# A change to a kernel

A Trainium2 kernel in raw Bass. Each change is traced through the code before it is run; then its result is given, and at the end why.

## The inputs

From the reference program:

~~~python
kernel_name = 'mk_prb_d1_jaxref_r8_40f429'
~~~

The reference program's inputs, by name, type and shape:

~~~text
L0_attn_x: float32 [4, 512, 128]
L0_attn_Wq: float32 [128, 128]
L0_attn_bq: float32 [128]
L0_attn_Wk: float32 [128, 128]
L0_attn_bk: float32 [128]
L0_attn_Wv: float32 [128, 128]
L0_attn_bv: float32 [128]
L0_attn_Wo: float32 [128, 128]
L0_attn_bo: float32 [128]
L0_ffn_w_ln1: float32 [128]
L0_ffn_w_ln2: float32 [128]
L0_ffn_W_kvd: float32 [128, 32]
L0_ffn_W_qd: float32 [128, 32]
L0_ffn_W_ku: float32 [32, 64]
L0_ffn_W_qu: float32 [32, 64]
L0_ffn_W_vu: float32 [32, 128]
L0_ffn_W_ropeq: float32 [32, 64]
L0_ffn_W_ropek: float32 [128, 64]
L0_ffn_W_o: float32 [128, 128]
L0_ffn_Wg_s: float32 [128, 128]
L0_ffn_Wu_s: float32 [128, 128]
L0_ffn_Wd_s: float32 [128, 128]
L0_ffn_Wg_r: float32 [7, 128, 128]
L0_ffn_Wu_r: float32 [7, 128, 128]
L0_ffn_Wd_r: float32 [7, 128, 128]
L0_ffn_W_router: float32 [128, 7]
L0_ffn_routing_bias: float32 [7]
~~~

## The kernel

This version passes the check below. Parts that the changes do not touch are left out, as marked.

~~~python
from contextlib import ExitStack
import numpy as np
import concourse.bass as bass
from concourse import mybir
F32 = mybir.dt.float32
BF16 = mybir.dt.bfloat16
U32 = mybir.dt.uint32
ALU = mybir.AluOpType
ACT = mybir.ActivationFunctionType
AX = mybir.AxisListType
P = 128
B = 4
S = 512
D = 128
H = 16
HD = 8
HH = HD // 2
LAT = D // 4
NT = S // P
TILES = B * NT
CHUNK = 16
DIL = 3
PAIR = 2 * CHUNK
LPH_CHUNKS = -(-S // (DIL * CHUNK))
LPH_PAIRS = -(-LPH_CHUNKS // 2)
LOCAL_PAIRS = S // PAIR
PAIRS = LOCAL_PAIRS + DIL * LPH_PAIRS
SX = LPH_CHUNKS * CHUNK * DIL
X = H // 2
VX = 2 * HD + 2
ER = 7
NE = ER + 1
LN_EPS = 1e-5
RMS_EPS = 1e-5
SCALE = float(HD) ** -0.5
NEG = -1e30
TERMS = 6
STORES = ((slice(0, 3), slice(3, 5), slice(5, 6)), (slice(1, 6, 2), slice(0, 5, 4), slice(2, 3)))
SLOT = 64
SHIFT_ROW = TERMS * HD
STACK_ROWS = SHIFT_ROW + 2
FILL = SLOT - SHIFT_ROW
P_RING = 2
PT_RING = 1
KD_PARTS = 4
OUTPUT_AT = 3
WARM = {("WF",): 14, ("XT", 0, 1): 8, ("MA", 0, 0): 6}
def columns(widths):
    at, found = 0, {}
    for name, width in widths:
        found[name] = slice(at, at + width)
        at += width
    return found, at
WIDE, WIDE_END = columns([(n, D) for n in ("Wq", "Wk", "Wv", "Wo")] + [("W_ropek", H * HH), ("W_o", D), ("W_router", ER)]
                         + [(n, 1) for n in ("bq", "bk", "bv", "w_ln1", "w_ln2")])
LATS, LAT_END = columns([("W_kvd", D), ("W_qd", D), ("W_ku", H * HH), ("W_qu", H * HH), ("W_ropeq", H * HH),
                         ("W_vu", D)])
BANKS = {"A": 2, "B": 3, "M": 2}
def local_units():
    units = []
    for first in range(0, PAIRS, 8):
        pairs = range(first, min(first + 8, PAIRS))
        runs = []
        for n, p in enumerate(pairs):
# ... lines 65 to 78 left out
LUNITS = local_units()
NLU = len(LUNITS)
LOCAL_UNITS = LOCAL_PAIRS // 8
QUADS = -(-PAIRS // 4)
LOCAL_QUADS = LOCAL_PAIRS // 4
SEGMENTS = ((0, LOCAL_QUADS), (LOCAL_QUADS, QUADS))
def pair_tokens(pair):
    if pair < LOCAL_PAIRS:
        return PAIR * pair, 1, PAIR
    r, n = divmod(pair - LOCAL_PAIRS, LPH_PAIRS)
    return r + DIL * PAIR * n, DIL, min(PAIR, (LPH_CHUNKS - 2 * n) * CHUNK)
GROUP_ORDER = [0, 1, 2, 3]
LEAD = 2
def score_units():
    units = []
    for g in GROUP_ORDER:
        for i in reversed(range(NT)):
            n = S // ((i + 1) * P)
            units += [(i, list(range(h, min(h + n, 4 * g + 4)))) for h in range(4 * g, 4 * g + 4, n)]
    return units
UNITS = score_units()
PER_GROUP = len(UNITS) // (H // 4)
def exp_units(g, j):
    n = max(1, 512 // (S - j * P))
    return [list(range(h, h + n)) for h in range(4 * g, 4 * g + 4, n)]
SPREAD = {
    "scores": [(-0.425, 4.13)],
    "local": [(-0.415, 0.151), (0.682, 1.537), (1.566, 2.55), (2.462, 3.111)],
    "project": [(-0.241, 0.196), (0.2, 1.358), (1.405, 2.134)],
    "stacks": [(-0.922, -0.922), (0.514, 0.514), (1.48, 1.48), (2.141, 2.141)],
    "values": [(-2.253, -2.253), (0.262, 0.262), (1.367, 1.367), (3.099, 3.099)],
    "norm": [(1.467, 1.901), (2.152, 2.731), (3.484, 3.677), (4.411, 4.977)],
    "experts": [(3.974, 5.368)],
    "statistics": [(-1.535, -1.535)],
}
def merged(*parts):
    keyed = [(lo + (hi - lo) * (k + 0.5) / len(one), n, k, step)
             for n, (one, lo, hi) in enumerate(parts) for k, step in enumerate(one)]
    return [step for x in sorted(keyed, key=lambda x: x[:3]) for step in (x[3] if isinstance(x[3], list) else [x[3]])]
def plan():
    def project(b):
        return [("LN", b), ("XT", b, 0), ("LK", b), ("LQ", b)] + [("LV", b, n) for n in range(-(-QUADS // 4))] + [("XT", b, 1), ("MA", b, 0), ("MB", b, 0),
                ("MA", b, 1), ("MB", b, 1)]
    def scores():
        groups = [(b, g) for b in range(B) for g in GROUP_ORDER]
        found, shift, late = [], [], []
        for n in range(len(groups) + LEAD):
            here = groups[n] if n < len(groups) else None
            back = groups[n - LEAD] if n >= LEAD else None
            exps = [("E",) + back + (j, u) for j in range(NT) for u in range(len(exp_units(back[1], j)))] if back else []
            for k in range(PER_GROUP):
                unit = []
                if here:
                    unit.append(("S", here[0], PER_GROUP * GROUP_ORDER.index(here[1]) + k))
                if back:
                    unit.append(exps[k])
                found.append(unit + late + (shift if k == 1 else []))
                late = []
                if back and (k + 1 == PER_GROUP or exps[k + 1][3] != exps[k][3]):
                    late = [("PV",) + exps[k][1:4]]
                if back and k == OUTPUT_AT and n > LEAD:
                    done = groups[n - LEAD - 1]
                    found.append([("Y",) + done])
                    if done[1] == GROUP_ORDER[-1]:
                        found += [[("YT", done[0])], [("X1", done[0])]]
            shift = [("SHIFT",) + here] if here else []
        b = B - 1
        return found + [late, [("Y", b, GROUP_ORDER[-1])], [("YT", b)], [("X1", b)]]
    def norm(b):
        return [("R2", b), ("R3", b), ("X2T", b), ("ROUTE", b), ("PICK", b)]
    def local(b):
        steps = [("VD", b, 0)]
        for k in range(NLU + 1):
            if k < NLU:
                steps.append(("LS", b, k))
            if k == NLU - 1:
                steps += [("KD", b + 1, n) for n in range(KD_PARTS)] if b + 1 < B else [("WX",)]
            if k:
                steps.append(("LO", b, k - 1))
                if k == LOCAL_UNITS:
                    steps.append(("VD", b, 1))
            if k < NLU:
                steps += [("LR", b, k), ("PT", b, k)]
            if k:
                steps.append(("LT", b, k - 1))
        return steps + [("LW", b)]
    def experts(batches):
        moe = [(c, e) for c in batches for e in range(NE)]
        steps = []
        for n in range(len(moe) + 1):
            if n < len(moe):
                steps.append(("GU",) + moe[n])
            if n:
                steps.append(("DOWN",) + moe[n - 1])
        return steps
    first = project(0)
    lead = [step for step in first if step == ("XT", 0, 1) or step[0] in ("MA", "MB")]
    steps = first[:1] + [("WF",)] + lead + [("ST", 0)]
    steps += [step for step in first[1:] if step not in lead] + [("KD", 0, n) for n in range(KD_PARTS)]
    at = SPREAD
    lists = [(experts(range(B)), *at["experts"][0]), (scores(), *at["scores"][0])]
    for b in range(B):
        lists += [(local(b), *at["local"][b]),
                  (norm(b), *at["norm"][b]), ([("ST", b)] if b else [], *at["stacks"][b]),
                  ([("MV", b)], *at["values"][b])]
    for b in range(1, B):
        lists.append(([("STATS", 1)] * (b == 1) + project(b), *at["project"][b - 1]))
    lists.append(([("STATS", 0)], *at["statistics"][0]))
    steps += merged(*lists)
    at = {step: n for n, step in enumerate(steps)}
    assert all(at["PICK", b] < at["DOWN", b, 1] and at["X1", b] < at["R2", b] for b in range(B))
    return steps
def bank_uses(step):
    kind = step[0]
    if kind in ("S", "LS", "DOWN"):
        return [("A", step)]
    if kind == "E":
        return [("B", step)]
    if kind == "GU":
        return [("B", step + (m,)) for m in range(2)]
    if kind in ("WF", "XT", "LQ", "LK", "MA", "MB", "MV", "SHIFT", "Y", "YT", "X1", "LV", "PT", "LO", "LT", "LW",
                "X2T", "ROUTE"):
        return [("M", step)]
    return []
class Ring:
    def __init__(self, steps, name):
        uses = [use for step in steps for ring, use in bank_uses(step) if ring == name]
        self.bank = {use: n % BANKS[name] for n, use in enumerate(uses)}
        self.count = {use: n // BANKS[name] + 1 for n, use in enumerate(uses)}
def numbers(steps, kinds):
    return {s: n + 1 for n, s in enumerate([s for s in steps if s[0] in kinds])}
def as_bf16(a):
    bits = np.ascontiguousarray(a, np.float32).view(np.uint32).astype(np.uint64)
    return ((bits + 0x7FFF + ((bits >> 16) & 1)) >> 16).astype(np.uint16)
def halves(square):
    return np.tile(np.concatenate([square[0:SLOT], square[SLOT:]], axis=1), (2, 1))
# ... lines 215 to 235 left out
def build(nc, io, out):
    steps = plan()
# ... lines 238 to 246 left out
    with ExitStack() as ctx:
        def sb(name, shape, dt=F32):
            return ctx.enter_context(nc.sbuf_tensor(name, shape, dt))
        def psum(name, shape):
            return ctx.enter_context(nc.psum_tensor(name, shape, F32))
        def sem(name):
            return ctx.enter_context(nc.semaphore(name))
# ... lines 254 to 287 left out
        qT = sb("qT", [P, SX])
        kT = sb("kT", [P, SX])
        q_part = sb("q_part", [P, 2, PAIRS, PAIR])
        k_part = sb("k_part", [P, 2, PAIRS * CHUNK])
        head_mask = sb("head_mask", [P, X])
        k_diag = sb("k_diag", [P, 2, X, PAIRS * CHUNK])
# ... lines 294 to 302 left out
        rot = sb("rot", [P, 2, S])
        parts = sb("parts", [P, 2, 3, S], BF16)
        rest = sb("rest", [P, S])
        turned = [p_loc] + [rest] * (B - 1)
# ... lines 307 to 321 left out
        hid = [late[:, GATE0 + S * (n + 2):GATE0 + S * (n + 3)] for n in range(2)]
        weighted = [q_part[:, n].rearrange("p a n -> p (a n)")[:, 0:S].rearrange("p (i d) -> p i d", i=NT) for n in range(2)]
        rt = sb("rt", [P, 6, NT, 8])
        rt_idx = sb("rt_idx", [P, NT, 8], U32)
        rt_sum = sb("rt_sum", [P, 2, NT])
        expert_w = sb("expert_w", [P, TILES, 8])
        parts_dram = nc.dram_tensor("parts_dram", [2, 2, 2, SLOT, H // 2 * S], BF16, kind="Internal").ap()
        v_dram = nc.dram_tensor("v_dram", [B, P, X, QUADS, VX], F32, kind="Internal").ap()
        rows_dram = io["c_rows"].bitcast(BF16)
        x_in = [sem(f"x_in{b}") for b in range(B)]
        eye_in, masks_in, rope_in = sem("eye_in"), sem("masks_in"), sem("rope_in")
        wide_in, lat_in = sem("wide_in"), sem("lat_in")
        late_in = sem("late_in")
        experts_in = sem("experts_in")
        k_ones_in = [sem(f"k_ones_in{i}") for i in range(2)]
        k_diag_by_dve, k_diag_by_act = sem("k_diag_by_dve"), sem("k_diag_by_act")
        heads_in = sem("heads_in")
        k_part_ready, q_part_ready = sem("k_part_ready"), sem("q_part_ready")
        v_out, v_diag_in = sem("v_out"), sem("v_diag_in")
        v_zeroed, v_rows_set = sem("v_zeroed"), sem("v_rows_set")
        parts_out = [sem(f"parts_out{side}") for side in range(2)]
        rows_out = sem("rows_out")
        stacks_in = [sem(f"stacks_in{i}") for i in range(2)]
        shift_in = [sem(f"shift_in{g}") for g in range(H // 4)]
        out_done = sem("out_done")
        set_up = sem("set_up")
# ... lines 348 to 359 left out
        rot_ready = sem("rot_ready")
# ... lines 361 to 368 left out
        v_step, g_step = sem("v_step"), sem("g_step")
        def view(tile, *dims):
            return bass.AP(tile.tensor, tile.offset, [list(tile.ap[0])] + [list(d) for d in dims])
        def bank_of(use):
            ring, i, _ = where[use]
            return banks[ring][i]
        def p_of(n):
            return p_mla[(n - 1) % P_RING]
        def loc_no(step):
            return NLU * step[1] + step[2]
        def loc_step(kind, t):
            return (kind, t // NLU, t % NLU)
        def loc_rows(step):
            return min(P, PAIR * len(LUNITS[step[2]][0]))
        def loc_tiles(step):
            return -(-len(LUNITS[step[2]][0]) // 4)
        def wait_full(eng, use):
            ring, i, n = where[use]
            eng.wait_ge(full[ring][i], n)
        def wait_drained(eng, use):
            ring, i, n = where[use]
            eng.wait_ge(drained[ring][i], n)
        def wait_free(eng, use):
            ring, i, n = where[use]
            if n > 1:
                eng.wait_ge(drained[ring][i], n - 1)
        def full_by(ins, use):
            ins.then_inc(full[where[use][0]][where[use][1]], 1)
        def drained_by(ins, use):
            ins.then_inc(drained[where[use][0]][where[use][1]], 1)
        PV_PER_B = NT * (H // 4)
        STACK_IN = 16 * 2
        SHIFT_IN = 16 * 2
        block = ctx.enter_context(nc.Block())
        @block.sync
        def _(sp):
            xv = io["x"].rearrange("b (i p) d -> p b i d", p=P)
            def load_x(b):
                sp.dma_start(x[:, b * NT:(b + 1) * NT, :], xv[:, b]).then_inc(x_in[b], 16)
# ... lines 408 to 413 left out
            for b in range(1, B):
                load_x(b)
            sp.dma_start(on_all[:], io["on_all"].broadcast_to((P, D + ER))).then_inc(late_in, 16)
            sp.dma_start(expert_ids[:], io["c_experts"]).then_inc(late_in, 16)
            sp.dma_start(head_mask[:], io["c_heads"]).then_inc(heads_in, 16)
            for n in range(2):
                for side in range(2):
# ... lines 421 to 426 left out
            for step in steps:
# ... lines 428 to 432 left out
                if kind == "VD":
                    i0, i1 = SEGMENTS[step[2]]
                    sp.wait_ge(v_out, 16 * (b + 1))
                    if step[2]:
                        wait_full(sp, ("LO", b, LOCAL_UNITS - 1))
                    elif b:
                        wait_full(sp, ("LO", b - 1, NLU - 1))
                    else:
                        sp.wait_ge(v_zeroed, 1)
                    for g in range(X):
                        sp.dma_start(v_diag[CHUNK * g:CHUNK * g + CHUNK, g, :, 0:i1 - i0, :].rearrange("k q i c -> k q (i c)"),
                                     v_dram[b, :, g, i0:i1, :].rearrange("(q k) i c -> k q (i c)", k=CHUNK)).then_inc(v_diag_in, 16)
                if kind == "MB":
                    side = step[2]
                    if b >= 2:
                        sp.wait_ge(stacks_in[b % 2], STACK_IN * (b // 2))
                    for part in range(3):
# ... lines 450 to 455 left out
                        for hp in range(2):
                            to = parts_dram[b % 2, side, hp, 0:SHIFT_ROW, :].rearrange("(t d) (a n) -> (d a) t n", d=HD, n=S)
                            sp.dma_start(to[:, terms, :], parts[hp::2, side, part:part + 1, :]
                                         .broadcast_to((SLOT, nt, S))).then_inc(parts_out[side], 16)
                if kind == "ST":
                    if b >= 2:
# ... lines 462 to 464 left out
                    for side in range(2):
# ... lines 466 to 468 left out
                        sp.dma_start(dst[0:SLOT + SHIFT_ROW].rearrange("p a n -> p (a n)"),
                                     src[0:SLOT + SHIFT_ROW, :]).then_inc(stacks_in[b % 2], 16)
                if kind == "SHIFT":
                    _, b, g = step
# ... lines 473 to 477 left out
                if kind == "WX":
                    wait_full(sp, ("LS", B - 1, NLU - 1))
                    for n, name in enumerate(("Wg", "Wu", "Wd")):
                        sp.dma_start(w_exp[:, 0, n, :], io[name + "_s"]).then_inc(experts_in, 16)
# ... lines 482 to 488 left out
        def _(pool):
            own = [0]
            def link(ins):
                own[0] += 1
                ins.then_inc(g_step, 1)
                pool.wait_ge(g_step, own[0])
            def root(n, batches, rows=2):
                c = slice(batches[0] * NT, (batches[-1] + 1) * NT)
                pool.wait_ge(sqrt_in, n)
                nc.gpsimd.tensor_tensor(nrm[:, 6:6 + rows, c], nrm[:, 4:4 + rows, c], half[:, 0:rows, c],
                                        ALU.pow).then_inc(sqrt_out, 1)
                pool.wait_ge(sqrt_out, n)
            link(nc.gpsimd.memset(half[:], 0.5))
            link(nc.gpsimd.memset(k_part[:], 0.0))
            link(nc.gpsimd.memset(q_part[:], 0.0))
            nc.gpsimd.memset(v_rows[:], 1.0).then_inc(v_rows_set, 1)
            pool.wait_ge(v_rows_set, 1)
            root(1, range(1))
            nc.gpsimd.memset(pT_loc[:], 0.0).then_inc(pT_cleared, 1)
            pool.wait_ge(pT_cleared, 1)
            for step in steps:
                if step == ("STATS", 0):
                    root(2, range(1, B))
                if step[0] == "LN":
                    b = step[1]
                    tb = slice(b * NT, (b + 1) * NT)
                    pool.wait_ge(xn_ready, b + 1)
                    if b:
                        wait_full(pool, ("XT", b - 1, 1))
                        link(nc.gpsimd.tensor_tensor(xr[:], xn[:, tb, :],
                                                     nrm[:, 3, tb].unsqueeze(2).broadcast_to((P, NT, D)), ALU.mult))
                        pool.sem_inc(xr_ready, 1)
                    pool.wait_ge(late_in, 16 * 2)
                    link(nc.gpsimd.tensor_tensor(x[:, tb, :], x[:, tb, :],
                                                 bo_all.unsqueeze(1).broadcast_to((P, NT, D)), ALU.add))
                    pool.sem_inc(bias_added, 1)
                if step[0] == "LK":
                    b = step[1]
                    wait_drained(pool, step)
                    if b:
                        pool.wait_ge(k_diag_by_act, b * KD_PARTS)
                        pool.wait_ge(k_diag_by_dve, b * KD_PARTS)
                    else:
                        pool.wait_ge(tails_ready, 1)
                    for top in range(2):
                        rows = slice(SLOT * top, SLOT * top + SLOT)
                        for par in range(2):
                            to = k_part[rows, par ^ top]
                            n = LPH_PAIRS - (par if LPH_CHUNKS % 2 else 0)
                            link(nc.gpsimd.tensor_copy(to[:, 0:S // 2].rearrange("p (n k) -> p n k", k=CHUNK),
                                                       view(kT[rows, CHUNK * par:], (PAIR, LOCAL_PAIRS), (1, CHUNK))))
                            link(nc.gpsimd.tensor_copy(
                                view(to[:, S // 2:], (CHUNK * LPH_PAIRS, DIL), (CHUNK, n), (1, CHUNK)),
                                view(kT[rows, DIL * CHUNK * par:], (1, DIL), (DIL * PAIR, n), (DIL, CHUNK))))
                    pool.sem_inc(k_part_ready, 1)
                if step[0] == "KD":
                    _, b, n = step
                    if n == 0:
                        wait_drained(pool, ("LQ", b))
                        if b:
                            wait_full(pool, ("LS", b - 1, NLU - 1))
                    top, par = divmod(n, 2)
                    rows = slice(SLOT * top, SLOT * top + SLOT)
                    to, col = q_part[rows, par ^ top], CHUNK * par
                    m = LPH_PAIRS - (par if LPH_CHUNKS % 2 else 0)
                    link(nc.gpsimd.tensor_copy(view(to[:, 0:1, col:], (PAIR, LOCAL_PAIRS), (1, CHUNK)),
                                               view(qT[rows, CHUNK * par:], (PAIR, LOCAL_PAIRS), (1, CHUNK))))
                    nc.gpsimd.tensor_copy(
                        view(to[:, LOCAL_PAIRS:, col:], (PAIR * LPH_PAIRS, DIL), (PAIR, m), (1, CHUNK)),
                        view(qT[rows, DIL * CHUNK * par:], (1, DIL), (DIL * PAIR, m), (DIL, CHUNK))).then_inc(q_part_ready, 1)
                    pool.wait_ge(q_part_ready, KD_PARTS * b + n + 1)
                if step[0] == "R2":
                    b = step[1]
                    tb = slice(b * NT, (b + 1) * NT)
                    root(b + 3, [b], 1)
                    wait_drained(pool, ("X1", b))
                    wait_drained(pool, ("LW", b))
                    link(nc.gpsimd.tensor_tensor(x[:, tb, :], x[:, tb, :], x1[:], ALU.add))
                    pool.sem_inc(summed, 1)
                if step == ("MB", 0, 0):
                    pool.wait_ge(rounded[0], 1)
                    nc.gpsimd.tensor_tensor(rest[:], rot[:, 0, :], parts[:, 0, 0, :], ALU.subtract).then_inc(rest_ready, 1)
                    pool.wait_ge(rounded[0], 2)
                    pool.wait_ge(rest_ready, 1)
                    nc.gpsimd.tensor_tensor(parts[:, 0, 2, :], rest[:], parts[:, 0, 1, :],
                                            ALU.subtract).then_inc(split_ready, 1)
                    pool.wait_ge(split_ready, 1)
                if step[0] == "DOWN":
                    _, c, e = step
                    tb = slice(c * NT, (c + 1) * NT)
                    if e == 0:
                        pool.wait_ge(summed, c + 1)
                    wait_drained(pool, step)
                    link(nc.gpsimd.tensor_tensor(x[:, tb, :], x[:, tb, :], weighted[down_no[step] % 2], ALU.add))
                    pool.sem_inc(added, 1)
                if step[0] == "MB" and step[1] > 0:
                    _, b, side = step
                    n = 2 * b + side + 1
                    pool.wait_ge(rot_ready, n)
                    pool.wait_ge(split_ready, n - 1)
                    if side == 0:
                        pool.wait_ge(parts_out[0], 16 * 6 * b)
                        pool.wait_ge(parts_out[1], 16 * 6 * b)
                    whole = rot[:, side, :]
                    hi, mid, lo = (parts[:, side, t, :] for t in range(3))
                    link(nc.gpsimd.tensor_copy(hi, whole))
                    link(nc.gpsimd.tensor_tensor(rest[:], whole, hi, ALU.subtract))
                    link(nc.gpsimd.tensor_copy(mid, rest[:]))
                    nc.gpsimd.tensor_tensor(lo, rest[:], mid, ALU.subtract).then_inc(split_ready, 1)
                    pool.wait_ge(split_ready, n)
        @block.scalar
        def _(act):
            nc.scalar.memzero(v_diag[:].rearrange("p x q i c -> p (x q i c)")).then_inc(v_zeroed, 1)
            act.wait_ge(wide_in, 16)
            def drain(use, dst, src, bias=None, scale=None):
                wait_full(act, use)
                if bias is None and scale is None:
                    ins = nc.scalar.copy(dst, src)
                elif bias is None:
                    ins = nc.scalar.activation(dst, src, ACT.Copy, scale=scale)
                else:
                    ins = nc.scalar.activation(dst, src, ACT.Identity, bias=bias)
                drained_by(ins, use)
            for step in steps:
                kind, b = step[0], step[1] if len(step) > 1 else 0
                bank = bank_of(step) if step in where else None
                if kind == "XT":
                    dst = xrT[:, b, :] if step[2] else xnT[:, b % 2, 0:S]
                    drain(step, dst, bank[:], scale=cols[:, 3:4] if step[2] else None)
                elif kind == "LQ":
                    if b:
                        act.wait_ge(q_part_ready, KD_PARTS * b)
                    drain(step, qT[:, 0:S], bank[:], bias=cols[:, 0:1])
                elif kind == "LK":
                    if b:
                        act.wait_ge(k_part_ready, b)
                    drain(step, kT[:, 0:S], bank[:], bias=cols[:, 1:2])
                elif kind == "LV":
                    n = step[2]
                    if n == 0 and b:
                        act.wait_ge(v_out, 16 * b)
                    elif n == 0:
                        act.wait_ge(v_rows_set, 1)
                    i1 = min(4 * n + 4, QUADS)
                    rows = slice(0, PAIR * (PAIRS - 4 * (i1 - 1)) if i1 == QUADS and PAIRS % 4 else P)
                    drain(step, v_rows[rows, :, 4 * n:i1, 1:VX - 1].rearrange("p x i c -> p i x c"),
                          bank[rows, 0:D * (i1 - 4 * n)].rearrange("p (i x c) -> p i x c", x=X, c=2 * HD))
                elif kind == "KD":
                    _, b, n = step
                    if n == 0:
                        act.wait_ge(heads_in, 16)
                        act.wait_ge(k_part_ready, b + 1)
                        if b:
                            wait_full(act, ("LS", b - 1, NLU - 1))
                    x = KD_PARTS + n
                    nc.scalar.activation(k_diag[:, :, x, :], k_part[:], ACT.Copy,
                                         scale=head_mask[:, x:x + 1]).then_inc(k_diag_by_act, 1)
                elif kind == "MV":
                    if b >= 2:
                        act.wait_ge(pv_done, PV_PER_B * (b - 1))
                    if b < 2:
                        act.wait_ge(ones_set, 2)
                    drain(step, v_mla[:, b % 2, :, :, 0:HD], bank[:].rearrange("p (i h d) -> p i h d", i=NT, h=H))
                elif step == ("MB", 0, 0):
                    act.wait_ge(rot_ready, 1)
                    nc.scalar.copy(parts[:, 0, 0, :], rot[:, 0, :]).then_inc(rounded[0], 1)
                    act.wait_ge(rest_ready, 1)
                    nc.scalar.copy(parts[:, 0, 1, :], rest[:]).then_inc(rounded[0], 1)
# ... lines 657 to 713 left out
                elif kind == "DOWN":
# ... lines 715 to 719 left out
                    else:
                        wait_full(act, ("LS", B - 1, NLU - 1))
                    if e == 0:
                        act.wait_ge(picked, c + 1)
# ... lines 724 to 732 left out
        def _(dve):
            own = [0]
            def link(ins):
                own[0] += 1
                ins.then_inc(v_step, 1)
                dve.wait_ge(v_step, own[0])
            def begin_statistics(batches):
# ... lines 740 to 750 left out
                link(nc.vector.reciprocal(nrm[:, 2, c], nrm[:, 4, c]))
                nc.vector.tensor_tensor(nrm[:, 5, c], mv[:, c, 1], nrm[:, 2, c], ALU.mult).then_inc(sqrt_in, 1)
            def end_statistics(batches, n):
                c = slice(batches[0] * NT, (batches[-1] + 1) * NT)
                dve.wait_ge(sqrt_out, n)
                link(nc.vector.reciprocal(nrm[:, 2, c], nrm[:, 6, c]))
                link(nc.vector.tensor_scalar(nrm[:, 1, c], nrm[:, 7, c], RMS_EPS, None, ALU.add))
                link(nc.vector.reciprocal(nrm[:, 3, c], nrm[:, 1, c]))
# ... lines 759 to 766 left out
            for step in steps:
# ... lines 768 to 770 left out
                if step == ("LK", 0):
# ... lines 772 to 774 left out
                    nc.vector.tensor_scalar(qT[:, S:], attnT[:, S:], cols[:, 0:1], None,
                                            ALU.add).then_inc(tails_ready, 1)
                    nc.vector.memset(s_loc[:], 0.0).then_inc(ones_set, 1)
                    nc.vector.memset(v_mla[:, :, :, :, HD:], 1.0).then_inc(ones_set, 1)
# ... lines 779 to 800 left out
                elif kind == "LN":
# ... lines 802 to 808 left out
                    for t in range(b * NT, b * NT + NT):
                        last = nc.vector.tensor_scalar(xn[:, t, :], x[:, t, :], mv[:, t, 0:1], nrm[:, 2, t:t + 1],
                                                       ALU.subtract, ALU.mult)
                    last.then_inc(xn_ready, 1)
                elif kind in ("MA", "MB"):
                    side, which = step[2], int(kind == "MB")
                    if b and which == 0:
                        dve.wait_ge(split_ready, 2 * (b - 1) + side + 1)
                    if which and (b or side):
                        dve.wait_ge(rot_ready, 2 * b + side)
                    if which and b:
                        dve.wait_ge(split_ready, 2 * b + side)
                    dve.wait_ge(rope_in, 16)
                    wait_full(dve, step)
                    dst = turned[b][:] if which else rot[:, side, :]
                    drained_by(nc.vector.tensor_tensor(dst, bank[:], rope[:, which, :], ALU.mult), step)
                    if which:
                        wait_drained(dve, step)
                        nc.vector.tensor_tensor(rot[:, side, :], rot[:, side, :], turned[b][:], ALU.add).then_inc(rot_ready, 1)
                    if step == ("MB", 0, 1):
                        left = turned[0]
                        dve.wait_ge(rot_ready, 2)
                        nc.vector.tensor_copy(parts[:, 1, 0, :], rot[:, 1, :]).then_inc(rounded[1], 1)
                        dve.wait_ge(rounded[1], 1)
                        link(nc.vector.tensor_tensor(left[:], rot[:, 1, :], parts[:, 1, 0, :], ALU.subtract))
                        nc.vector.tensor_copy(parts[:, 1, 1, :], left[:]).then_inc(rounded[1], 1)
                        dve.wait_ge(rounded[1], 2)
                        dve.wait_ge(split_ready, 1)
                        nc.vector.tensor_tensor(parts[:, 1, 2, :], left[:], parts[:, 1, 1, :],
                                                ALU.subtract).then_inc(split_ready, 1)
                elif kind == "KD":
                    n = step[2]
                    if n == 0:
                        dve.wait_ge(heads_in, 16)
                        dve.wait_ge(k_part_ready, b + 1)
                        if b:
                            wait_full(dve, ("LS", b - 1, NLU - 1))
                    nc.vector.tensor_scalar(k_diag[:, :, n, :], k_part[:], head_mask[:, n:n + 1], None,
                                            ALU.mult).then_inc(k_diag_by_dve, 1)
                elif kind == "S":
                    i, heads = UNITS[step[2]]
                    w = (i + 1) * P
                    wait_full(dve, step)
                    src = bank[:, 0:w * len(heads)].rearrange("p (h k) -> p h k", k=w)
                    g, m = heads[0] // 4, heads[0] % 4
                    if i >= 2:
# ... lines 855 to 858 left out
                        drained_by(nc.vector.tensor_tensor_reduce(differences[:, 0:w], masked16[:, S - w:],
                                                                  bank[:, 0:w], -1.0, -NEG, ALU.add, ALU.min, dst), step)
                    else:
                        dst = neg_max[:, g, m:m + len(heads), i]
# ... lines 863 to 954 left out
                elif kind == "PICK":
# ... lines 956 to 970 left out
                    for n in range(2):
                        link(nc.vector.tensor_tensor(rt[:, 4 + n, :, :], rt[:, 0, :, n:n + 1].broadcast_to((P, NT, 8)),
                                                     expert_ids[:].unsqueeze(1).broadcast_to((P, NT, 8)), ALU.is_equal))
                        link(nc.vector.tensor_tensor(rt[:, 4 + n, :, :], rt[:, 4 + n, :, :],
                                                     rt[:, 2, :, n:n + 1].broadcast_to((P, NT, 8)), ALU.mult))
                    nc.vector.tensor_tensor(expert_w[:, tb, :], rt[:, 4, :, :], rt[:, 5, :, :], ALU.add).then_inc(picked, 1)
                    dve.wait_ge(picked, b + 1)
                elif kind == "GU":
# ... lines 979 to 992 left out
        def _(pe):
            pe.wait_ge(set_up, 1)
            pe.wait_ge(eye_in, 16)
            def half_of(h):
                return slice(SLOT * (h // 8), SLOT * (h // 8) + SLOT)
            def maxima_matmul(step, n):
                b, (i, heads) = step[1], UNITS[step[2]]
                h, w = heads[n], (i + 1) * P
                rows = slice(half_of(h).start, half_of(h).start + SHIFT_ROW)
                return nc.tensor.matmul(bank_of(step)[:, n * w:(n + 1) * w],
                                        q_stack[b % 2][rows, h % 8, i * P:(i + 1) * P],
                                        k_stack[b % 2][rows, h % 8, 0:w], start=n == 0, stop=i >= 2,
                                        skip_group_check=True)
            def maxima_mask(step, n, low):
                i, heads = UNITS[step[2]]
                w = (i + 1) * P
                return nc.tensor.matmul(bank_of(step)[:, (n + 1) * w - P + low * SLOT:(n + 1) * w],
                                        half_eye[half_of(heads[n]), low, :],
                                        half_causal[half_of(heads[n]), low, low * SLOT:], start=False, stop=True,
                                        skip_group_check=True)
            def exp_matmul(step, m):
                _, b, g, j, u = step
                h, w = exp_units(g, j)[u][m], S - j * P
                rows = slice(half_of(h).start, half_of(h).start + STACK_ROWS)
                nc.tensor.matmul(bank_of(step)[:, m * w:(m + 1) * w], k_stack[b % 2][rows, h % 8, j * P:(j + 1) * P],
                                 q_stack[b % 2][rows, h % 8, j * P:], start=m == 0, stop=False, skip_group_check=True)
            def exp_mask(step, m, low):
                _, b, g, j, u = step
                w = S - j * P
                return nc.tensor.matmul(bank_of(step)[:, m * w:m * w + SLOT * (low + 1)],
                                        half_eye[half_of(4 * g), low, :],
                                        half_causalT[half_of(4 * g), low, 0:SLOT * (low + 1)],
                                        start=False, stop=True, skip_group_check=True)
            for step in steps:
# ... lines 1027 to 1048 left out
                elif kind in ("LQ", "LK"):
                    pe.wait_ge(wide_in, 16)
                    wait_drained(pe, ("XT", b, 0))
                    full_by(nc.tensor.matmul(bank[:], w_attn[:, int(kind == "LK"), :], xnT[:, b % 2, 0:S], start=True,
                                             stop=True), step)
                elif kind in ("MA", "MB"):
                    wait_drained(pe, ("WF",))
                    wait_drained(pe, ("XT", b, 1))
                    full_by(nc.tensor.matmul(bank[:], w_mla[:, step[2], int(kind == "MB")].rearrange("p d a e -> p (d a e)"), xrT[:, b, :], start=True,
                                             stop=True), step)
                elif kind == "MV":
                    wait_drained(pe, ("XT", b, 1))
                    wait_drained(pe, ("WF",))
                    for i in range(NT):
                        last = nc.tensor.matmul(bank[:, i * D:(i + 1) * D], xrT[:, b, i * P:(i + 1) * P], w_mla_v[:],
                                                start=True, stop=True)
                    full_by(last, step)
                elif kind == "S":
                    if step[2] == 0:
                        pe.wait_ge(stacks_in[b % 2], STACK_IN * (b // 2 + 1))
                    if step not in waits_for_e:
                        for n in range(len(UNITS[step[2]][1])):
                            last = maxima_matmul(step, n)
# ... lines 1072 to 1130 left out
                elif kind == "LV":
                    for pair in range(16 * step[2], min(16 * step[2] + 16, PAIRS)):
                        first, stp, n = pair_tokens(pair)
                        j, c = pair % 4, D * (pair // 4 % 4)
                        last = nc.tensor.matmul(bank[PAIR * j:PAIR * j + n, c:c + D].rearrange("p (x g d) -> p x g d", x=X, g=2),
                                                xnT[:, b % 2, first:first + stp * (n - 1) + 1:stp],
                                                w_attn[:, 2, :].rearrange("p (g x d) -> p x g d", g=2, x=X),
                                                start=True, stop=True, skip_group_check=True)
                    full_by(last, step)
                elif kind == "LS":
                    if step[2] == 0:
                        pe.wait_ge(k_diag_by_dve, KD_PARTS * (b + 1))
                        pe.wait_ge(k_diag_by_act, KD_PARTS * (b + 1))
                        pe.wait_ge(q_part_ready, KD_PARTS * (b + 1))
                    pairs = LUNITS[step[2]][0]
                    for t in range(loc_tiles(step)):
                        for a in range(2):
                            for j, pair in enumerate(pairs[4 * t:4 * t + 4]):
                                c = 2 * P * t + P * a
                                last = nc.tensor.matmul(bank[PAIR * j:PAIR * j + PAIR, c:c + P], q_part[:, a, pair, :],
                                                        k_diag[:, a, :, CHUNK * pair:CHUNK * pair + CHUNK],
                                                        start=True, stop=True, skip_group_check=True)
                    full_by(last, step)
# ... lines 1154 to 1183 left out
                elif kind == "LW":
                    wait_drained(pe, ("LT", b, NLU - 1))
                    for i in range(NT):
                        last = nc.tensor.matmul(bank[:, i * D:(i + 1) * D], attnT[:, i * P:(i + 1) * P], w_attn[:, 3, :],
# ... lines 1188 to 1212 left out
_TURNED = ("Wq", "Wk", "Wv", "Wo", "W_kvd", "W_qd")
_NAMES = ["L0_attn_" + n for n in ("x", "Wq", "bq", "Wk", "bk", "Wv", "bv", "Wo", "bo")] + ["L0_ffn_" + n for n in (
    "w_ln1", "w_ln2", "W_kvd", "W_qd", "W_ku", "W_qu", "W_vu", "W_ropeq", "W_ropek", "W_o", "Wg_s", "Wu_s", "Wd_s",
    "Wg_r", "Wu_r", "Wd_r", "W_router", "routing_bias")]
def kernel(**inputs):
# ... lines 1218 to 1232 left out
    for name, a in laid.items():
        arrays[f"in_{name}"] = a
        io[name] = nc.dram_tensor(f"in_{name}", a.shape, _mybir.dt.from_np(a.dtype), kind="ExternalInput").ap()
    out = nc.dram_tensor("out_0", (B, S, D), _mybir.dt.float32, kind="ExternalOutput").ap()
# ... lines 1237 to 1240 left out
~~~

## The check

Each version is built for the chip and then run in the instruction-level simulator with its race detector on. The run must end, and the outputs must be finite and agree with the reference within bounds. A version can fail by a data race, a semaphore race, a deadlock, NaN or inf, wrong values, a read of memory that it has not written, or a refusal by the build. The simulator fills memory that was never written with NaN and refuses most reads of bytes that still belong to an earlier tile.

## Change 1, to the kernel above

~~~diff
--- before.py
+++ after.py
@@ -44,7 +44,7 @@
 PT_RING = 1
 KD_PARTS = 4
 OUTPUT_AT = 3
-WARM = {("WF",): 14, ("XT", 0, 1): 8, ("MA", 0, 0): 6}
+WARM = {("WF",): 6}
 def columns(widths):
     at, found = 0, {}
     for name, width in widths:
@@ -109,6 +109,7 @@
     "values": [(-2.253, -2.253), (0.262, 0.262), (1.367, 1.367), (3.099, 3.099)],
     "norm": [(1.467, 1.901), (2.152, 2.731), (3.484, 3.677), (4.411, 4.977)],
     "experts": [(3.974, 5.368)],
+    "spreads": [(0.3, 0.65), (1.57, 1.62), (2.47, 2.52)],
     "statistics": [(-1.535, -1.535)],
 }
 def merged(*parts):
@@ -151,8 +152,8 @@
         for k in range(NLU + 1):
             if k < NLU:
                 steps.append(("LS", b, k))
-            if k == NLU - 1:
-                steps += [("KD", b + 1, n) for n in range(KD_PARTS)] if b + 1 < B else [("WX",)]
+            if k == NLU - 1 and b + 1 == B:
+                steps.append(("WX",))
             if k:
                 steps.append(("LO", b, k - 1))
                 if k == LOCAL_UNITS:
@@ -162,6 +163,13 @@
             if k:
                 steps.append(("LT", b, k - 1))
         return steps + [("LW", b)]
+    def spreads(b):
+        steps = []
+        for k in range(NLU):
+            steps.append(("KU", b, k))
+            if k in (LOCAL_UNITS - 1, NLU - 1):
+                steps.append(("QD", b, int(k == NLU - 1)))
+        return steps
     def experts(batches):
         moe = [(c, e) for c in batches for e in range(NE)]
         steps = []
@@ -174,7 +182,8 @@
     first = project(0)
     lead = [step for step in first if step == ("XT", 0, 1) or step[0] in ("MA", "MB")]
     steps = first[:1] + [("WF",)] + lead + [("ST", 0)]
-    steps += [step for step in first[1:] if step not in lead] + [("KD", 0, n) for n in range(KD_PARTS)]
+    steps += [step for step in first[1:] if step not in lead]
+    steps += [("KD", 0, n) for n in range(KD_PARTS)] + [("QD", 0, n) for n in range(2)]
     at = SPREAD
     lists = [(experts(range(B)), *at["experts"][0]), (scores(), *at["scores"][0])]
     for b in range(B):
@@ -183,10 +192,15 @@
                   ([("MV", b)], *at["values"][b])]
     for b in range(1, B):
         lists.append(([("STATS", 1)] * (b == 1) + project(b), *at["project"][b - 1]))
+        lists.append((spreads(b), *at["spreads"][b - 1]))
     lists.append(([("STATS", 0)], *at["statistics"][0]))
     steps += merged(*lists)
     at = {step: n for n, step in enumerate(steps)}
     assert all(at["PICK", b] < at["DOWN", b, 1] and at["X1", b] < at["R2", b] for b in range(B))
+    assert all(at["LQ", b] < at["KU", b, 0] and at["LS", b - 1, k] < at["KU", b, k] < at["LS", b, k]
+               for b in range(1, B) for k in range(NLU))
+    assert all(at["LS", b - 1, (LOCAL_UNITS - 1, NLU - 1)[n]] < at["QD", b, n] < at["LS", b, (0, LOCAL_UNITS)[n]]
+               for b in range(1, B) for n in range(2))
     return steps
 def bank_uses(step):
     kind = step[0]
@@ -335,6 +349,7 @@
         experts_in = sem("experts_in")
         k_ones_in = [sem(f"k_ones_in{i}") for i in range(2)]
         k_diag_by_dve, k_diag_by_act = sem("k_diag_by_dve"), sem("k_diag_by_act")
+        k_diag_by_pool = sem("k_diag_by_pool")
         heads_in = sem("heads_in")
         k_part_ready, q_part_ready = sem("k_part_ready"), sem("q_part_ready")
         v_out, v_diag_in = sem("v_out"), sem("v_diag_in")
@@ -526,8 +541,10 @@
                     b = step[1]
                     wait_drained(pool, step)
                     if b:
-                        pool.wait_ge(k_diag_by_act, b * KD_PARTS)
-                        pool.wait_ge(k_diag_by_dve, b * KD_PARTS)
+                        pool.wait_ge(k_diag_by_act, KD_PARTS)
+                        pool.wait_ge(k_diag_by_dve, KD_PARTS)
+                        if b > 1:
+                            pool.wait_ge(k_diag_by_pool, NLU * (b - 1))
                     else:
                         pool.wait_ge(tails_ready, 1)
                     for top in range(2):
@@ -541,22 +558,43 @@
                                 view(to[:, S // 2:], (CHUNK * LPH_PAIRS, DIL), (CHUNK, n), (1, CHUNK)),
                                 view(kT[rows, DIL * CHUNK * par:], (1, DIL), (DIL * PAIR, n), (DIL, CHUNK))))
                     pool.sem_inc(k_part_ready, 1)
-                if step[0] == "KD":
-                    _, b, n = step
-                    if n == 0:
+                if step[0] == "KU":
+                    _, b, k = step
+                    wait_full(pool, ("LS", b - 1, k))
+                    if k == 0:
+                        pool.wait_ge(heads_in, 16)
+                        pool.wait_ge(k_part_ready, b + 1)
+                    pairs = LUNITS[k][0]
+                    c = slice(CHUNK * pairs[0], CHUNK * (pairs[-1] + 1))
+                    w = c.stop - c.start
+                    for a in range(2):
+                        ins = nc.gpsimd.tensor_tensor(k_diag[:, a, :, c],
+                                                      k_part[:, a, c].unsqueeze(1).broadcast_to((P, X, w)),
+                                                      head_mask[:].unsqueeze(2).broadcast_to((P, X, w)), ALU.mult)
+                        if a == 0:
+                            link(ins)
+                    ins.then_inc(k_diag_by_pool, 1)
+                    pool.wait_ge(k_diag_by_pool, NLU * (b - 1) + k + 1)
+                if step[0] == "QD":
+                    _, b, dilated = step
+                    if not dilated:
                         wait_drained(pool, ("LQ", b))
-                        if b:
-                            wait_full(pool, ("LS", b - 1, NLU - 1))
-                    top, par = divmod(n, 2)
-                    rows = slice(SLOT * top, SLOT * top + SLOT)
-                    to, col = q_part[rows, par ^ top], CHUNK * par
-                    m = LPH_PAIRS - (par if LPH_CHUNKS % 2 else 0)
-                    link(nc.gpsimd.tensor_copy(view(to[:, 0:1, col:], (PAIR, LOCAL_PAIRS), (1, CHUNK)),
-                                               view(qT[rows, CHUNK * par:], (PAIR, LOCAL_PAIRS), (1, CHUNK))))
-                    nc.gpsimd.tensor_copy(
-                        view(to[:, LOCAL_PAIRS:, col:], (PAIR * LPH_PAIRS, DIL), (PAIR, m), (1, CHUNK)),
-                        view(qT[rows, DIL * CHUNK * par:], (1, DIL), (DIL * PAIR, m), (DIL, CHUNK))).then_inc(q_part_ready, 1)
-                    pool.wait_ge(q_part_ready, KD_PARTS * b + n + 1)
+                    if b:
+                        wait_full(pool, ("LS", b - 1, NLU - 1 if dilated else LOCAL_UNITS - 1))
+                    for top in range(2):
+                        for par in range(2):
+                            rows = slice(SLOT * top, SLOT * top + SLOT)
+                            to, col = q_part[rows, par ^ top], CHUNK * par
+                            m = LPH_PAIRS - (par if LPH_CHUNKS % 2 else 0)
+                            if dilated:
+                                ins = nc.gpsimd.tensor_copy(
+                                    view(to[:, LOCAL_PAIRS:, col:], (PAIR * LPH_PAIRS, DIL), (PAIR, m), (1, CHUNK)),
+                                    view(qT[rows, DIL * CHUNK * par:], (1, DIL), (DIL * PAIR, m), (DIL, CHUNK)))
+                            else:
+                                ins = nc.gpsimd.tensor_copy(view(to[:, 0:1, col:], (PAIR, LOCAL_PAIRS), (1, CHUNK)),
+                                                            view(qT[rows, CHUNK * par:], (PAIR, LOCAL_PAIRS), (1, CHUNK)))
+                            link(ins)
+                    pool.sem_inc(q_part_ready, 1)
                 if step[0] == "R2":
                     b = step[1]
                     tb = slice(b * NT, (b + 1) * NT)
@@ -584,12 +622,15 @@
                 if step[0] == "MB" and step[1] > 0:
                     _, b, side = step
                     n = 2 * b + side + 1
-                    pool.wait_ge(rot_ready, n)
+                    whole = rot[:, side, :]
+                    wait_drained(pool, ("MA", b, side))
+                    wait_drained(pool, step)
+                    link(nc.gpsimd.tensor_tensor(whole, whole, turned[b][:], ALU.add))
+                    pool.sem_inc(rot_ready, 1)
                     pool.wait_ge(split_ready, n - 1)
                     if side == 0:
                         pool.wait_ge(parts_out[0], 16 * 6 * b)
                         pool.wait_ge(parts_out[1], 16 * 6 * b)
-                    whole = rot[:, side, :]
                     hi, mid, lo = (parts[:, side, t, :] for t in range(3))
                     link(nc.gpsimd.tensor_copy(hi, whole))
                     link(nc.gpsimd.tensor_tensor(rest[:], whole, hi, ALU.subtract))
@@ -617,7 +658,7 @@
                     drain(step, dst, bank[:], scale=cols[:, 3:4] if step[2] else None)
                 elif kind == "LQ":
                     if b:
-                        act.wait_ge(q_part_ready, KD_PARTS * b)
+                        act.wait_ge(q_part_ready, 2 * b)
                     drain(step, qT[:, 0:S], bank[:], bias=cols[:, 0:1])
                 elif kind == "LK":
                     if b:
@@ -637,9 +678,7 @@
                     _, b, n = step
                     if n == 0:
                         act.wait_ge(heads_in, 16)
-                        act.wait_ge(k_part_ready, b + 1)
-                        if b:
-                            wait_full(act, ("LS", b - 1, NLU - 1))
+                        act.wait_ge(k_part_ready, 1)
                     x = KD_PARTS + n
                     nc.scalar.activation(k_diag[:, :, x, :], k_part[:], ACT.Copy,
                                          scale=head_mask[:, x:x + 1]).then_inc(k_diag_by_act, 1)
@@ -822,7 +861,7 @@
                     wait_full(dve, step)
                     dst = turned[b][:] if which else rot[:, side, :]
                     drained_by(nc.vector.tensor_tensor(dst, bank[:], rope[:, which, :], ALU.mult), step)
-                    if which:
+                    if which and b == 0:
                         wait_drained(dve, step)
                         nc.vector.tensor_tensor(rot[:, side, :], rot[:, side, :], turned[b][:], ALU.add).then_inc(rot_ready, 1)
                     if step == ("MB", 0, 1):
@@ -840,9 +879,7 @@
                     n = step[2]
                     if n == 0:
                         dve.wait_ge(heads_in, 16)
-                        dve.wait_ge(k_part_ready, b + 1)
-                        if b:
-                            wait_full(dve, ("LS", b - 1, NLU - 1))
+                        dve.wait_ge(k_part_ready, 1)
                     nc.vector.tensor_scalar(k_diag[:, :, n, :], k_part[:], head_mask[:, n:n + 1], None,
                                             ALU.mult).then_inc(k_diag_by_dve, 1)
                 elif kind == "S":
@@ -1138,10 +1175,13 @@
                                                 start=True, stop=True, skip_group_check=True)
                     full_by(last, step)
                 elif kind == "LS":
-                    if step[2] == 0:
-                        pe.wait_ge(k_diag_by_dve, KD_PARTS * (b + 1))
-                        pe.wait_ge(k_diag_by_act, KD_PARTS * (b + 1))
-                        pe.wait_ge(q_part_ready, KD_PARTS * (b + 1))
+                    if b:
+                        pe.wait_ge(k_diag_by_pool, NLU * (b - 1) + step[2] + 1)
+                    elif step[2] == 0:
+                        pe.wait_ge(k_diag_by_dve, KD_PARTS)
+                        pe.wait_ge(k_diag_by_act, KD_PARTS)
+                    if step[2] in (0, LOCAL_UNITS):
+                        pe.wait_ge(q_part_ready, 2 * b + (2 if step[2] else 1))
                     pairs = LUNITS[step[2]][0]
                     for t in range(loc_tiles(step)):
                         for a in range(2):
~~~

### Trace

1. The hunks, in order.
- `WARM` keeps only `("WF",): 6`; the code that uses it is left out.
- `SPREAD` gains `"spreads"`: three (lo, hi) spans, for b = 1, 2, 3.
- `local` loses the `KD` steps for b+1; `WX` stays for the last batch.
- `spreads(b)` is new: `KU` steps over `NLU` units and two `QD` steps. `KD` remains only for batch 0, followed by `QD(0,0)`, `QD(0,1)`. Two asserts are added.
- Semaphore `k_diag_by_pool` is new.
- Pool `LK`: waits on `k_diag_by_act/dve` become 4, with a new wait on `k_diag_by_pool`.
- Pool `KD` becomes `KU` (writes `k_diag`, reads `k_part`, `head_mask`) and `QD` (writes `q_part`, reads `qT`).
- Pool `MB`, b > 0: Pool now adds `turned[b]` into `rot` and increments `rot_ready`; DVE does so only for b == 0.
- ACT `LQ` waits `q_part_ready` at 2*b. ACT and DVE `KD` drop their b > 0 waits.
- PE `LS` waits on `k_diag_by_pool`, and on `q_part_ready` at units 0 and `LOCAL_UNITS`.

2. Constants. `LPH_CHUNKS` = ceil(512/48) = 11, `LPH_PAIRS` = 6, `LOCAL_PAIRS` = 16, `PAIRS` = 16 + 18 = 34. The loop `range(0, PAIRS, 8)` gives firsts 0, 8, 16, 24, 32, so `NLU` = 5, taking one unit per first (the body of `local_units` is partly left out). `LOCAL_UNITS` = 2, `QUADS` = 9.

3. `WARM`: fewer entries. The lines that read it are left out, and nothing printed depends on the removed keys.

4. Batch 0. `KD(0,n)` on DVE and ACT fill `k_diag` heads 0-3 and 4-7, each with increments up to 4, after `k_part_ready` 1. `QD(0,0)` and `QD(0,1)` each do four linked copies and one `pool.sem_inc(q_part_ready, 1)`, giving 1 then 2. `LS(0,0)` waits dve 4, act 4, q_part 1; `LS(0,2)` waits q_part 2. Counts agree, and all four (top, par) copies of each half are covered.

5. `KU` operands. For k = 0, c = 0:128, w = 128; for k = 4, pairs 32-33, c = 512:544, w = 32. Output `k_diag[:, a, :, c]` is [128, 8, w]; the inputs are broadcasts of `k_part[:, a, c]` and `head_mask`, all SBUF fp32. The Trainium skill bars Pool from PSUM, and this elementwise multiply touches only SBUF. Column a=0 is linked, a=1 increments `k_diag_by_pool`, and both finish before the count is seen. Head mask x selects the same head scaling that DVE and ACT applied with `head_mask[:, x:x + 1]`.

6. Does `KU(1,k)` overwrite `k_diag` while PE still reads it? `wait_full(pool, ("LS", b - 1, k))` follows the reads of exactly those columns, and `LS(0,0)` itself waited on both earlier writers. Closed.

7. Plan positions come from `lo + (hi - lo) * (k + 0.5) / len(one)`. `spreads(b)` has seven steps: KU0, KU1, QD0, KU2, KU3, KU4, QD1. For b = 1 over (0.3, 0.65) the pitch is 0.05: KU(1,0) 0.325, KU(1,1) 0.375, QD(1,0) 0.425, KU(1,2) 0.475, KU(1,3) 0.525, KU(1,4) 0.575, QD(1,1) 0.625.
The new asserts: LS(0,·) ends before 0.151 and LS(1,0) comes after 0.682, so b = 1 holds. For b = 2, `local(2)` has 28 steps, LS(2,0) at about 1.619, QD(2,0) at about 1.588; holds. For b = 3, LS(3,0) at about 2.496, QD(3,0) at about 2.488; holds. So the plan builds.

8. The asserts relate `KU` to `LQ` and `LS` but not to the next batch's `LK`. Where is `LK(2)` relative to `KU(1,·)`? `project(2)` uses `at["project"][1]` = (0.2, 1.358). Its steps: LN, XT, LK, LQ, LV x 3, XT, MA, MB, MA, MB = 12. `LK` is index 2: 0.2 + 1.158 * 2.5/12 = 0.441. So the order is KU(1,0), KU(1,1), QD(1,0), LK(2), KU(1,2), KU(1,3), KU(1,4).

9. Pool at `LK(2)`: b = 2, so `if b > 1: pool.wait_ge(k_diag_by_pool, NLU * (b - 1))` requires 5. Who increments it? Only `ins.then_inc(k_diag_by_pool, 1)` under Pool's own `KU`. Before this point Pool has issued KU(1,0) and KU(1,1): value 2. The other three increments belong to KU(1,2), KU(1,3), KU(1,4), which Pool issues from the same `for step in steps:` loop after `LK(2)`. The wait blocks Pool's instruction stream, so those instructions are never reached. The Trainium skill gives each engine its own instruction stream and program counter; no other engine can supply the count. Pool waits on itself for ever.

10. Is the value perhaps reached by counting the initial units differently? If a unit count other than 5 came from the left-out lines, `NLU * (b - 1)` would still equal all KU(1,·), and the last of them would still be placed near the end of the span 0.3 to 0.65, after 0.441. The conclusion does not depend on those lines.

11. Batch 3 repeats it: `LK(3)` at 1.405 + 0.729 * 2.5/12 = 1.557, while KU(2,0) is at about 1.574. The wait for 10 would precede every KU(2,·). Before the change, `KD(1,n)` sat inside `local(0)`, ending by 0.151, so its waits were met ahead of `LK(2)`.

12. ACT at `LQ(2)`, position 0.2 + 1.158 * 3.5/12 = 0.538, waits `q_part_ready` 4, which needs QD(1,1), behind the blocked Pool. PE and DVE follow through the banks.

13. Remaining: Pool's `MB`. DVE writes `rest` through `turned[b]` and Pool reads it after `wait_drained(pool, step)`; `rot` after `wait_drained(pool, ("MA", b, side))`. DVE's next write to `rest` waits `split_ready` 2*b + side, which follows Pool's last read. DVE's waits `rot_ready` 2*b + side match Pool's single increments: MB(1,0) raises it to 3, MB(1,1) waits 3. No race appears here.

14. Steps 4, 6 and 13 show no earlier race in the changed accesses. The self-wait in step 9 is certain on every schedule, because both the wait and its increments lie on one in-order stream in the wrong order. The forecast is a hang at Pool's `LK(2)`, with the simulator unable to proceed.

Verdict before the run: it deadlocks (chance of passing: 3 in 100).

### Result

The version deadlocked.

~~~text
DeadlockException: Deadlock detected!
simulate(): machine quiescent with 13 timeline(s) still parked — deadlock:
  Core 0: PL waits for an instruction of its own.
  Core 0: PL is stuck at I-488 (TensorCopy, kernel.py:555): k_diag_by_pool (Sem115) is 2 and must be >= 5. PL I-508 (TensorTensor, kernel.py:571) would add 1, but comes 10 instructions after this wait, on the same engine; 12 more instructions would add to it.
  Core 0: ACT is stuck at I-1041 (EventSemaphore, just before kernel.py:651): q_part_ready (Sem118) is 3 and must be >= 4. PL I-529 (EventSemaphore, just before kernel.py:628) would add 1, but comes 22 instructions after I-488, where PL is stuck; 4 more instructions would add to it.
  Core 0: DVE is stuc
~~~

## Trying a fix

Step 9 found this fault: the message's `PL` I-488 is Pool's `LK(2)`, holding `k_diag_by_pool` at 2 below 5, while `KU(1,2)`'s I-508 comes later. Steps 11 and 12 name the same slip at `LK(3)` and ACT's `q_part_ready` 3 below 4. Moving both spans cures the order.

~~~diff
--- before.py
+++ after.py
@@ -110,5 +110,5 @@
     "norm": [(1.467, 1.901), (2.152, 2.731), (3.484, 3.677), (4.411, 4.977)],
     "experts": [(3.974, 5.368)],
-    "spreads": [(0.3, 0.65), (1.57, 1.62), (2.47, 2.52)],
+    "spreads": [(0.2, 0.44), (1.5, 1.55), (2.47, 2.52)],
     "statistics": [(-1.535, -1.535)],
 }
@@ -200,4 +200,5 @@
     assert all(at["LQ", b] < at["KU", b, 0] and at["LS", b - 1, k] < at["KU", b, k] < at["LS", b, k]
                for b in range(1, B) for k in range(NLU))
+    assert all(at["KU", b, NLU - 1] < at["LK", b + 1] and at["QD", b, 1] < at["LQ", b + 1] for b in range(1, B - 1))
     assert all(at["LS", b - 1, (LOCAL_UNITS - 1, NLU - 1)[n]] < at["QD", b, n] < at["LS", b, (0, LOCAL_UNITS)[n]]
                for b in range(1, B) for n in range(2))
~~~

The last steps of `spreads(1)` and `spreads(2)` fall at about 0.423 and 1.546, before `LK(2)` at 0.441 and `LK(3)` at 1.557, so 5 and 10 are reached in time. `LS(0,4)` near 0 and `LS(1,4)` near 1.308 still come first. No count, wait or buffer changes. The remaining risk is a fault in the new Pool work or in left-out lines that the deadlock hid, which leaves a pass likely but not certain. Chance of passing: 84 in 100.

The patched version passed the check.

The run confirms the moved spans: the patched version passes, though it was not run on a chip. ACT's stop at `LQ(2)` is not the same slip, as the text before the run has it: the increment it lacks is Pool's, at `QD(1,1)`, behind the wait where Pool is stuck, so it follows from Pool's self-wait. The patch cures the fault by changing plan order alone, and the refill stays on Pool. It gives up room in the plan: the refill for batch 1 has a span of 0.24 instead of 0.35. The new assert refuses the old order at build for batches 1 and 2, the only ones with `KU` steps and a later `LK`. No run tested it alone.

## Why change 1 failed

An engine cannot pass a wait whose missing increments come later in its own stream. The rule comes from the code and the message. In the passing kernel `LK` waited on `k_diag_by_act` and `k_diag_by_dve`, raised by other engines at `KD` steps placed earlier in the plan.

A chip (not run) would hang too: the Trainium skill's page "Debugging Trainium Hangs" lists unsatisfiable waits as a cause.

The trace in hindsight. The forecast was right, by the true cause. Steps 8 and 9 decided it, and step 12's stop of ACT at `LQ(2)` is confirmed too.

Step 2 took `NLU` = 5 partly from left-out lines; the message's required count settles it. Step 11's repeat at `LK(3)` recounts correctly but was never reached; the patched version moves that span as well. Step 13's finding of no race in Pool's `MB` fits the patched version, which keeps those lines and passed.

To carry over. When work moves onto the engine that also waits for it, compute the merged plan's positions for every batch and check that each increment precedes its wait in that engine's stream. Asserts that order the work against other steps do not cover this.
